# A change to a kernel

A Trainium2 kernel in Tile for eight cores. Each change is traced through the code before it is run; then its result is given, and at the end why.

## The inputs

From the reference program:

~~~python
kernel_name = 'mk_perceiver_d1_seqx_r4_761e1c'
~~~

The reference program's inputs, by name, type and shape, before any split over the cores:

~~~text
x: bfloat16 [2, 256, 256]
ctx_1024: bfloat16 [2, 4096, 256]
L0_xattn_w_q: bfloat16 [256, 256]
L0_xattn_w_kv: bfloat16 [256, 32]
L0_xattn_w_concat: bfloat16 [256, 256]
L0_attn_W_qkv: bfloat16 [256, 3072]
L0_attn_b_qkv: bfloat16 [3072]
L0_attn_W_out: bfloat16 [1024, 256]
L0_attn_b_out: bfloat16 [256]
L0_ffn_gate_w: bfloat16 [16, 256]
L0_ffn_gate_bias: bfloat16 [16]
L0_ffn_Wg: bfloat16 [16, 128, 256]
L0_ffn_Wu: bfloat16 [16, 128, 256]
L0_ffn_Wd: bfloat16 [16, 256, 128]
L0_ffn_Ws_g: bfloat16 [256, 256]
L0_ffn_Ws_u: bfloat16 [256, 256]
L0_ffn_Ws_d: bfloat16 [256, 256]
~~~

## The kernel

This version passes the check below.

~~~python
import concourse.bass as bass
import concourse.tile as tile
from concourse import mybir
from concourse.masks import make_identity
BF = mybir.dt.bfloat16
F32 = mybir.dt.float32
ACT = mybir.ActivationFunctionType
ALU = mybir.AluOpType
AX = mybir.AxisListType
ET = mybir.EngineType
ALL = [list(range(8))]
R8 = ("core_a", "core_b", "hbm")
R4 = ("core_b", "hbm")
def input_shard_spec():
    return {
        "x": ("core_a", R4, None),
        "ctx_1024": ("core_a", R4, None),
        "L0_ffn_Wg": (R8, None, None),
        "L0_ffn_Wu": (R8, None, None),
        "L0_ffn_Wd": (R8, None, None),
        "L0_ffn_Ws_g": (R8, None),
        "L0_ffn_Ws_u": (R8, None),
        "L0_ffn_Ws_d": (R8, None),
    }
VW = 17
WG, WU, WD, WSG, WSU, WSD, WTOT = 0, 512, 1024, 1536, 1600, 1664, 1728
def kernel(tc, ins, outs):
    nc = tc.nc
    V, S, G, T, SP = nc.vector, nc.scalar, nc.gpsimd, nc.tensor, nc.sync
    mm = T.matmul
    with (
        tc.sbuf_pool(name="c", bufs=1) as cp,
        tc.sbuf_pool(name="w", bufs=3) as wp,
        tc.psum_pool(name="ps", bufs=1) as pp,
        tc.manual_schedule(engines={ET.PE, ET.Activation, ET.DVE, ET.Pool, ET.SP}),
    ):
        tiles = {}
        def tl(shape, dt, name):
            if name not in tiles:
                tiles[name] = cp.tile(shape, dt, name=name)
            return tiles[name]
        def bk(bank, name, dt=F32, n=1):
            return pp.tile([128, (512 if dt == F32 else 1024) * n], dt, offset=2048 * bank, name=name)
        x_in = tl([64, 256], BF, "x_in")
        ctx = tl([128, 8, 256], BF, "ctx")
        wq = tl([128, 2, 256], BF, "wq")
        wkv = tl([128, 2, 32], BF, "wkv")
        csrc = ins["ctx_1024"][0].rearrange("(p c) d -> p c d", c=8)
        SP.dma_start(out=x_in[:], in_=ins["x"][0])
        S.dma_start(out=ctx[:, 0:2, :], in_=csrc[:, 0:2, :])
        SP.dma_start(out=wkv[:], in_=ins["L0_xattn_w_kv"].rearrange("(c p) n -> p c n", p=128))
        S.dma_start(out=ctx[:, 2:4, :], in_=csrc[:, 2:4, :])
        SP.dma_start(out=wq[:], in_=ins["L0_xattn_w_q"].rearrange("(c p) n -> p c n", p=128))
        SP.dma_start(out=ctx[:, 4:8, :], in_=csrc[:, 4:8, :])
        wnat = tl([128, 3, 2, 256], BF, "wnat")
        wdn = tl([128, 2, 2, 128], BF, "wdn")
        wsn = tl([32, 3, 256], BF, "wsn")
        SP.dma_start(out=wnat[:, 0], in_=ins["L0_ffn_Wg"].rearrange("e i h -> i e h"))
        SP.dma_start(out=wnat[:, 1], in_=ins["L0_ffn_Wu"].rearrange("e i h -> i e h"))
        for e in range(2):
            SP.dma_start(out=wdn[:, e], in_=ins["L0_ffn_Wd"][e].rearrange("(c p) i -> p c i", p=128))
        for n, nm in enumerate(("g", "u", "d")):
            SP.dma_start(out=wsn[:, n], in_=ins["L0_ffn_Ws_" + nm][:, :])
        wqkv = tl([128, 2, 3072], BF, "wqkv")
        wqs = ins["L0_attn_W_qkv"].rearrange("(c p) n -> p c n", p=128)
        wc = tl([128, 2, 256], BF, "wc")
        wout = tl([128, 8, 256], BF, "wout")
        def kw(par, J):
            return (J // 2) * 4 + par * 2 + J % 2
        def late_loads():
            SP.dma_start(out=wqkv[:, :, 1024:2048], in_=wqs[:, :, 1024:2048])
            for hf in range(2):
                SP.dma_start(out=wc[64 * hf:64 * hf + 64], in_=ins["L0_xattn_w_concat"][128 * hf:128 * hf + 128].rearrange("(t p) n -> p t n", t=2))
            for s_ in range(2):
                for a_ in range(2):
                    SP.dma_start(out=wout[64 * s_:64 * s_ + 64, 4 * a_:4 * a_ + 4, :], in_=ins["L0_attn_W_out"].rearrange("(m s a d) n -> s a d m n", s=2, a=2, d=64)[s_, a_])
            SP.dma_start(out=wqkv[:, :, 0:1024], in_=wqs[:, :, 0:1024])
            SP.dma_start(out=wqkv[:, :, 2048:3072], in_=wqs[:, :, 2048:3072])
        bq = tl([128, 8], BF, "bq")
        bv = tl([128, 8], BF, "bv")
        bo = tl([1, 256], BF, "bo")
        gw = tl([16, 256], BF, "gw")
        gb = tl([1, 16], BF, "gb")
        bqkv = ins["L0_attn_b_qkv"]
        with nc.allow_non_contiguous_dma(reason="small bias"):
            SP.dma_start(out=bq[:], in_=bqkv[0:1024].rearrange("(k p) -> p k", p=128))
            for s_ in range(2):
                for a_ in range(2):
                    SP.dma_start(out=bv[64 * s_:64 * s_ + 64, 4 * a_:4 * a_ + 4], in_=bqkv[2048:3072].rearrange("(m s a d) -> s a d m", s=2, a=2, d=64)[s_, a_])
        SP.dma_start(out=bo[:], in_=ins["L0_attn_b_out"].rearrange("(o n) -> o n", o=1))
        SP.dma_start(out=gw[:], in_=ins["L0_ffn_gate_w"][:, :])
        SP.dma_start(out=gb[:], in_=ins["L0_ffn_gate_bias"].rearrange("(o n) -> o n", o=1))
        zer = tl([128, 512], BF, "zer")
        V.memset(zer[:], 0.0)
        mhalf = tl([128, 64], F32, "mhalf")
        ident = tl([128, 128], BF, "ident")
        make_identity(nc, ident[:])
        G.memset(mhalf[:], -0.5)
        mask = tl([64, 4], BF, "mask")
        G.memset(mask[:], 1.0)
        G.affine_select(out=mask[:], in_=mask[:], compare_op=ALU.is_ge, fill=0.0, base=0, pattern=[[-16, 4]], channel_multiplier=1)
        G.affine_select(out=mask[:], in_=mask[:], compare_op=ALU.is_ge, fill=0.0, base=15, pattern=[[16, 4]], channel_multiplier=-1)
        pay = tl([128, 1024 + 8 * VW], BF, "pay")
        PA = 256 + 8 * VW
        Qbd = tl([128, 2, 4, 128], BF, "Qbd")
        two_ones, two_qs = 1.0019378662109375, -3.7617454528808594
        V.memset(Qbd[64:128].rearrange("p a b c -> p (a b c)").bitcast(F32), two_qs)
        V.memset(pay[64:128, 0:256].bitcast(F32), two_ones)
        V.memset(pay[64:128, PA:PA + 768].bitcast(F32), two_ones)
        def kcol(ch):
            return ch * 128 if ch < 2 else PA + (ch - 2) * 128
        pv = pay[:, 256:PA].rearrange("p (c v) -> p c v", v=VW)
        G.memset(pv[:, :, 16:17], 1.0)
        onesm = tl([128, 128], BF, "onesm")
        G.memset(onesm[:], 1.0 / 256)
        ones1 = tl([1, 64], BF, "ones1")
        G.memset(ones1[:], 1.0)
        vs = tl([128, 2, 16, 65], BF, "vs")
        G.memset(vs[:, :, :, 64:65], 1.0)
        idx = tl([64, 16], F32, "idx")
        G.iota(idx[:], pattern=[[1, 16]], base=0, channel_multiplier=0, allow_small_or_imprecise_dtypes=True)
        m60 = tl([128, 1], F32, "m60")
        G.memset(m60[:], -60.0)
        tinyx = tl([1, 8, VW], BF, "tinyx")
        G.memset(tinyx[:], 0.0)
        G.memset(tinyx[:, :, 16:17], 1e-37)
        tinys = tl([128, 4, 65], BF, "tinys")
        G.memset(tinys[:], 0.0)
        G.memset(tinys[:, :, 64:65], 1e-37)
        ones128 = tl([128, 128], BF, "ones128")
        G.memset(ones128[:], 1.0)
        onesb = tl([1, 128], BF, "onesb")
        G.memset(onesb[:], 1.0)
        g8 = tl([64, 8], F32, "g8")
        G.memset(g8[:], -1e30)
        def pe_warm(dst, n):
            for _ in range(n):
                mm(dst, lhsT=zer[:, 0:128], rhs=zer[:, 0:dst.shape[-1]], start=True, stop=True, skip_group_check=True)
        wz = bk(4, "wz")
        pe_warm(wz[:, 0:512], 6)
        st = tl([64, 6], F32, "st")
        mv = tl([64, 2], F32, "mv")
        V.bn_stats(out=st[:], in_=x_in[:])
        V.bn_aggr(out=mv[:], in_=st[:])
        ve = tl([64, 1], F32, "ve")
        V.tensor_scalar(out=ve[:], in0=mv[:, 1:2], scalar1=1e-5, scalar2=None, op0=ALU.add)
        rs = tl([64, 1], F32, "rs")
        G.tensor_tensor(out=rs[:], in0=ve[:], in1=mhalf[0:64, 0:1], op=ALU.pow)
        xn = tl([64, 256], BF, "xn")
        V.tensor_scalar(out=xn[:], in0=x_in[:], scalar1=mv[:, 0:1], scalar2=rs[:], op0=ALU.subtract, op1=ALU.mult)
        wk8 = tl([128, 2, 4, 16], BF, "wk8")
        V.tensor_copy(wk8[:], wkv[:, :, 0:16].rearrange("p c (o d) -> p c o d", o=1).to_broadcast([128, 2, 4, 16]))
        ctxT = tl([128, 2, 1024], BF, "ctxT")
        def ctx_T(p, eng, bank):
            ps = bk(bank, f"cps{p}", BF)
            for k in range(2):
                for c in range(2):
                    T.transpose(ps[:, (c * 2 + k) * 128:(c * 2 + k + 1) * 128], ctx[:, 2 * p + k, c * 128:(c + 1) * 128], ident[:])
            eng(ctxT[:, :, p * 256:(p + 1) * 256], ps[:, 0:512].rearrange("p (c k) -> p c k", c=2))
        def ctx_K(p, eng, bank):
            ps = bk(bank, f"kps{p}")
            for c in range(2):
                mm(ps[0:64, 0:256], lhsT=wk8[:, c].rearrange("p a b -> p (a b)"), rhs=ctxT[:, c, p * 256:(p + 1) * 256], start=(c == 0), stop=(c == 1))
            eng(pay[0:64, kcol(2 * p):kcol(2 * p) + 256], ps[0:64, 0:256])
        vps_ = [None]
        def ctx_V(p):
            for ch in (2 * p, 2 * p + 1):
                for c in range(2):
                    mm(vps_[0][:, ch * 16:(ch + 1) * 16], lhsT=ctxT[:, c, ch * 128:(ch + 1) * 128], rhs=wkv[:, c, 16:32], start=(ch == 0 and c == 0), stop=(c == 1), skip_group_check=True)
        ctx_T(0, S.copy, 0)
        pe_warm(wz[:, 0:256], 1)
        ctx_T(1, S.copy, 1)
        tps = bk(5, "tps1", BF)
        for c in range(2):
            T.transpose(tps[:, c * 64:(c + 1) * 64], xn[:, c * 128:(c + 1) * 128], ident[0:64, 0:64])
        xnT = tl([128, 2, 64], BF, "xnT")
        V.tensor_copy(xnT[:].rearrange("p c f -> p (c f)"), tps[:, 0:128])
        pe_warm(wz[:, 0:256], 1)
        qps = bk(6, "qps")
        for ht in range(4):
            for c in range(2):
                mm(qps[0:64, ht * 64:(ht + 1) * 64], lhsT=wq[:, c, ht * 64:(ht + 1) * 64], rhs=xnT[:, c, :], start=(c == 0), stop=(c == 1))
        ctx_K(0, S.copy, 7)
        for hf in range(2):
            V.tensor_tensor(
                out=Qbd[0:64, hf],
                in0=qps[0:64, hf * 128:(hf + 1) * 128].rearrange("p (o q) -> p o q", o=1).to_broadcast([64, 4, 128]),
                in1=mask[:].rearrange("p (b o) -> p b o", o=1).to_broadcast([64, 4, 128]), op=ALU.mult,
            )
        ko = [tl([128, PA], BF, f"koa{j}") for j in range(3)], [tl([128, 768], BF, f"kob{j}") for j in range(3)]
        for j in range(3):
            G.memset(ko[1][j][64:128, :].bitcast(F32), two_ones)
        order = [(0, c) for c in range(8)] + [(j, c) for j in (1, 2, 3) for c in range(2)] + [(j, c) for j in (1, 2, 3) for c in range(2, 8)]
        ops_ = [None]
        NIT = 32
        def kt(i, n=128):
            s_, ch = order[i]
            return pay[0:n, kcol(ch):kcol(ch) + 128] if s_ == 0 else (ko[0][s_ - 1][0:n, ch * 128:(ch + 1) * 128] if ch < 2 else ko[1][s_ - 1][0:n, (ch - 2) * 128:(ch - 1) * 128])
        def vt(i):
            s_, ch = order[i]
            return pv[:, ch, :] if s_ == 0 else ko[0][s_ - 1][:, 256 + ch * VW:256 + (ch + 1) * VW]
        sps, Pt = {}, {}
        units = [[(0, 0), (1, 0)], [(0, 1), (1, 1)]] + [[(c, 0), (c, 1)] for c in range(2, NIT)]
        def do_S(i):
            if i >= NIT:
                pe_warm(bk(6, f"wz{i}"), 2 if i == NIT else 1)
                return
            sps[i] = bk(2 * (i % 2), f"sps{i}", F32, 2)
            for u, (c, hf) in enumerate(units[i]):
                mm(sps[i][:, u * 512:(u + 1) * 512], lhsT=kt(c), rhs=Qbd[:, hf].rearrange("p a b -> p (a b)"), start=True, stop=True)
        def do_exp(i):
            Pt[i] = wp.tile([128, 1024], BF, name=f"P{i}", tag="P", bufs=7)
            S.activation(Pt[i][:], sps[i][:], ACT.Exp, scale=0.25)
        def ops_floor():
            mm(ops_[0][:, 0:8 * VW], lhsT=onesb[:], rhs=tinyx[:].rearrange("p a b -> p (a b)"), start=True, stop=False, skip_group_check=True)
        def do_PV(i):
            for u, (c, hf) in enumerate(units[i]):
                for rb in range(4):
                    j = hf * 4 + rb
                    mm(
                        ops_[0][:, j * VW:(j + 1) * VW], lhsT=Pt[i][:, (u * 4 + rb) * 128:(u * 4 + rb + 1) * 128], rhs=vt(c),
                        start=False, stop=(i == NIT - 1), skip_group_check=True,
                    )
        ctx_K(1, S.copy, 5)
        do_S(0)
        ctx_T(2, V.tensor_copy, 7)
        do_S(1)
        ctx_T(3, V.tensor_copy, 5)
        vps_[0] = bk(4, "vps_")
        ctx_V(0)
        ctx_V(1)
        do_exp(0)
        do_S(2)
        ctx_K(2, V.tensor_copy, 6)
        do_exp(1)
        do_S(3)
        ctx_K(3, V.tensor_copy, 7)
        ctx_V(2)
        ctx_V(3)
        V.tensor_copy(pv[:, :, 0:16], vps_[0][:, 0:128].rearrange("p (k v) -> p k v", v=16))
        ops_[0] = bk(4, "ops")
        tb = [0]
        def pt(name, dt=BF):
            tb[0] ^= 1
            return bk(5 + tb[0], name, dt)
        bg = {}
        def at(i):
            def deco(f):
                bg.setdefault(i, []).append(f)
                return f
            return deco
        every_a = tl([128, 8, PA], BF, "every_a")
        every_b = tl([64, 8, 768], BF, "every_b")
        def gather(dst, src, nm):
            with tc.collective(replica_groups=ALL, shared_outs=[dst], sems=1) as cc:
                n = cc.remote_dma_broadcast_einops(dst, src, remote_sem=cc.sems[0], repeat="R p f -> S p R f")
                cc.wait_inc(cc.sems[0], n, acquire=[dst])
        slots = {}
        @at(0)
        def _():
            with tc.collective(replica_groups=ALL, shared_outs=[every_a[:], every_b[:]], sems=2) as cc:
                n = cc.remote_dma_broadcast_einops(every_a[:], pay[:, 0:PA], remote_sem=cc.sems[0], repeat="R p f -> S p R f")
                m = cc.remote_dma_broadcast_einops(every_b[:], pay[0:64, PA:], remote_sem=cc.sems[1], repeat="R p f -> S p R f")
                G.memset(wqkv[0:1, 0, 1024:1026], 0.0)
                cc.wait_inc(cc.sems[0], n, acquire=[every_a[:]])
                cc.wait_inc(cc.sems[1], m, acquire=[every_b[:]])
            late_loads()
        @at(1)
        def _():
            pid = V.partition_id()
            for j in range(3):
                slots[j] = V.snap((pid // 4) * 4 + (pid + (j + 1)) % 4)
            slots["b"] = V.snap((pid // 4) * 4)
        def take(j, b):
            ev = every_b if b else every_a
            V.tensor_copy((ko[1][j][0:64] if b else ko[0][j][:]).rearrange("p (o f) -> p o f", o=1), ev[:, bass.ds(slots[j], 1), :])
        for j in range(3):
            at(5)(lambda j=j: take(j, 0))
            at(11)(lambda j=j: take(j, 1))
        wt = tl([128, WTOT], BF, "wt")
        wall = tl([128, 8, WTOT], BF, "wall")
        def wtr(m, off):
            ps = pt(f"wps{m}")
            for e in range(2):
                for c in range(2):
                    k = e * 2 + c
                    T.transpose(ps[:, k * 128:(k + 1) * 128], wnat[:, m, e, c * 128:(c + 1) * 128] if m < 2 else wdn[:, e, c, :], ident[:])
            V.tensor_copy(wt[:, off:off + 512], ps[:, 0:512])
        at(6)(lambda: wtr(0, WG))
        at(8)(lambda: wtr(1, WU))
        at(10)(lambda: wtr(2, WD))
        wsT = tl([128, 2, 2, 256], BF, "wsT")
        @at(12)
        def _():
            ps = pt("wps3")
            for n in range(3):
                for c in range(2):
                    k = n * 2 + c
                    T.transpose(ps[:, k * 32:(k + 1) * 32], wsn[:, n, c * 128:(c + 1) * 128], ident[0:32, 0:32])
            V.tensor_copy(wt[:, WSG:WSG + 192], ps[:, 0:192])
            gather(wall[:], wt[:], "w")
            for m, off in ((0, WSG), (1, WSU)):
                for c in range(2):
                    G.tensor_copy(wsT[:, m, c, :].rearrange("p (r f) -> p r f", r=8), wall[:, :, off + c * 32:off + c * 32 + 32])
        wkT = tl([128, 8, 256], BF, "wkT")
        def wk_tr(J):
            ps = pt(f"wk{J}")
            for jj in range(2):
                j = J * 2 + jj
                for c in range(2):
                    T.transpose(ps[:, (jj * 2 + c) * 128:(jj * 2 + c + 1) * 128], wqkv[:, c, 1024 + j * 128:1024 + (j + 1) * 128], ident[:])
            V.tensor_scalar(out=wkT[:, 2 * J:2 * J + 2, :].rearrange("p a b -> p (a b)"), in0=ps[:, 0:512], scalar1=0.125, scalar2=None, op0=ALU.mult)
        for J in range(4):
            at(20 + 2 * J)(lambda J=J: wk_tr(J))
        xc = tl([64, 256], F32, "xc")
        xch = tl([64, 256], BF, "xch")
        xcl = tl([64, 256], BF, "xcl")
        wcc = tl([128, 2, 256], BF, "wcc")
        woutc = tl([128, 8, 256], BF, "woutc")
        boc = tl([1, 256], BF, "boc")
        wmean = tl([128, 10], F32, "wmean")
        bmean = tl([1, 1], F32, "bmean")
        @at(9)
        def _():
            V.tensor_scalar(out=xc[:], in0=x_in[:], scalar1=mv[:, 0:1], scalar2=None, op0=ALU.subtract)
            V.tensor_copy(xch[:], xc[:])
            V.tensor_tensor(out=xcl[:], in0=xc[:], in1=xch[:], op=ALU.subtract)
        bqx = tl([128, 8, 64], BF, "bqx")
        at(15)(lambda: V.tensor_copy(bqx[:], bq[:].rearrange("p (j o) -> p j o", o=1).to_broadcast([128, 8, 64])))
        @at(16)
        def _():
            V.reduce_sum(out=wmean[:, 0:2], in_=wc[:], axis=AX.X)
            V.tensor_scalar(out=wmean[:, 0:2], in0=wmean[:, 0:2], scalar1=1.0 / 256, scalar2=None, op0=ALU.mult)
            for t in range(2):
                V.tensor_scalar(out=wcc[:, t], in0=wc[:, t], scalar1=wmean[:, t:t + 1], scalar2=None, op0=ALU.subtract)
        def wo_mean(k4):
            V.reduce_sum(out=wmean[:, 2 + k4 * 4:6 + k4 * 4], in_=wout[:, 4 * k4:4 * k4 + 4], axis=AX.X)
            V.tensor_scalar(out=wmean[:, 2 + k4 * 4:6 + k4 * 4], in0=wmean[:, 2 + k4 * 4:6 + k4 * 4], scalar1=1.0 / 256, scalar2=None, op0=ALU.mult)
            for k in range(4 * k4, 4 * k4 + 4):
                V.tensor_scalar(out=woutc[:, k], in0=wout[:, k], scalar1=wmean[:, 2 + k:3 + k], scalar2=None, op0=ALU.subtract)
        at(17)(lambda: wo_mean(0))
        at(19)(lambda: wo_mean(1))
        acc = [None]
        gwT = tl([128, 2, 16], F32, "gwT")
        gb5 = tl([64, 16], F32, "gb5")
        id32 = tl([128, 128], F32, "id32")
        ident32 = id32[0:64, 0:64]
        wmb = tl([128, 10], BF, "wmb")
        bmb = tl([1, 1], BF, "bmb")
        cm = tl([64, 1], F32, "cm")
        gwc = tl([16, 256], F32, "gwc")
        gm1 = tl([16, 1], F32, "gm1")
        @at(2)
        def _():
            V.reduce_sum(out=bmean[:], in_=bo[:], axis=AX.X)
            V.tensor_scalar(out=bmean[:], in0=bmean[:], scalar1=1.0 / 256, scalar2=None, op0=ALU.mult)
            V.tensor_scalar(out=boc[:], in0=bo[:], scalar1=bmean[:], scalar2=None, op0=ALU.subtract)
            V.tensor_copy(id32[:], ident[:])
            V.tensor_copy(bmb[:], bmean[:])
            V.reduce_sum(out=gm1[:], in_=gw[:], axis=AX.X)
            V.tensor_scalar(out=gm1[:], in0=gm1[:], scalar1=1.0 / 256, scalar2=None, op0=ALU.mult)
            V.tensor_scalar(out=gwc[:], in0=gw[:], scalar1=gm1[:], scalar2=None, op0=ALU.subtract)
        def acc_start():
            acc[0] = bk(7, "acc")
            a = acc[0]
            for c in range(2):
                mm(a[:, c * 64:(c + 1) * 64], lhsT=xch[:, c * 128:(c + 1) * 128], rhs=ident[0:64, 0:64], start=(c == 0), stop=False, skip_group_check=True)
            for c in range(2):
                mm(a[:, c * 64:(c + 1) * 64], lhsT=xcl[:, c * 128:(c + 1) * 128], rhs=ident[0:64, 0:64], start=False, stop=False, skip_group_check=True)
        def const_c(ks):
            for k in ks:
                for c in range(2):
                    mm(acc[0][:, c * 64:(c + 1) * 64], lhsT=woutc[:, k, c * 128:(c + 1) * 128], rhs=bv[:, k:k + 1].to_broadcast([128, 64]), start=False, stop=False, skip_group_check=True)
        at(23)(lambda: V.tensor_copy(wmb[:], wmean[:]))
        @at(28)
        def _():
            ps = pt("cmp", F32)
            for k in range(8):
                mm(ps[0:64, 0:1], lhsT=bv[:, k:k + 1].to_broadcast([128, 64]), rhs=wmb[:, 2 + k:3 + k], start=(k == 0), stop=False)
            mm(ps[0:64, 0:1], lhsT=ones1[:], rhs=bmb[:], start=False, stop=True)
            V.tensor_scalar(out=cm[:], in0=ps[0:64, 0:1], scalar1=mv[:, 0:1], scalar2=None, op0=ALU.add)
        @at(14)
        def _():
            ps = pt("gwp", F32)
            for c in range(2):
                T.transpose(ps[:, c * 16:(c + 1) * 16], gwc[:, c * 128:(c + 1) * 128], ident32[0:16, 0:16])
            mm(ps[0:64, 32:48], lhsT=ones1[:], rhs=gb[:], start=True, stop=True, skip_group_check=True)
            V.tensor_scalar(out=gwT[:].rearrange("p a b -> p (a b)"), in0=ps[:, 0:32], scalar1=0.5, scalar2=None, op0=ALU.mult)
            V.scalar_tensor_tensor(out=gb5[:], in0=idx[:], scalar=-2.0 ** -22, in1=ps[0:64, 32:48], op0=ALU.mult, op1=ALU.add)
            V.tensor_scalar(out=gb5[:], in0=gb5[:], scalar1=0.5, scalar2=None, op0=ALU.add)
        x1ps_ = [None]
        def x1_start():
            x1ps_[0] = bk(5, "x1ps")
            for c in range(2):
                mm(x1ps_[0][:, c * 64:(c + 1) * 64], lhsT=xch[:, c * 128:(c + 1) * 128], rhs=ident[0:64, 0:64], start=(c == 0), stop=False, skip_group_check=True)
        epsr = tl([1, 64], F32, "epsr")
        one_f = tl([1, 64], F32, "one_f")
        G.memset(epsr[:], 256e-5)
        G.memset(one_f[:], 1.0)
        for i in range(NIT):
            if i > 1:
                do_exp(i)
                do_S(i + 2)
            if i == 3:
                ops_floor()
            for k in ((), (), (), (0, 1), (2, 3), (4, 5))[i] if i < 6 else (i,):
                do_PV(k)
            for f in bg.get(i, ()):
                f()
        x3 = tl([64, 256], BF, "x3")
        okall = tl([128, 8, 8], BF, "okall")
        flag = tl([64, 1], mybir.dt.int32, "flag")
        negones = tl([8, 128], BF, "negones")
        G.memset(negones[:], -1.0)
        def true_max(ssb, Ps):
            mx = tl([128, 8], F32, "mx")
            for b in range(8):
                ps = bk(4 + b % 2, f"tmx{b}")
                for kc_ in range(2):
                    T.transpose(ps[:, kc_ * 128:(kc_ + 1) * 128], ssb[:, kc_, b * 128:(b + 1) * 128], id32[:])
                V.tensor_reduce(out=mx[:, b:b + 1], in_=ps[:, 0:256], op=ALU.max, axis=AX.X)
            mB = bk(0, "mB", F32, 2)
            for b in range(8):
                mm(mB[:, b * 128:(b + 1) * 128], lhsT=mx[:, b:b + 1].to_broadcast([128, 128]), rhs=id32[:], start=True, stop=True)
            for kc_ in range(2):
                V.tensor_tensor(out=ssb[:, kc_, :], in0=ssb[:, kc_, :], in1=mB[:], op=ALU.subtract)
                S.activation(Ps[:, kc_, :], ssb[:, kc_, :], ACT.Exp)
        def slow_cross():
            segs = [(pay[0:64, 0:256], pay[0:64, PA:PA + 768])] + [(ko[0][j][0:64, 0:256], ko[1][j][0:64, :]) for j in range(3)]
            mx4 = tl([128, 8, 4], F32, "mx4")
            for j in range(8):
                hf, rb = divmod(j, 4)
                for g4 in range(4):
                    ps = bk(2 * (g4 % 2), f"mx{j}{g4}", F32, 2)
                    qb = Qbd[0:64, hf, rb, :]
                    sa, sb = segs[g4]
                    for lo, r in ((0, sa), (256, sb[:, 0:256]), (512, sb[:, 256:768])):
                        mm(ps[:, lo:lo + r.shape[-1]], lhsT=qb, rhs=r, start=True, stop=True, skip_group_check=True)
                    V.tensor_reduce(out=mx4[:, j, g4:g4 + 1], in_=ps[:], op=ALU.max, axis=AX.X)
            mxb = tl([128, 8], BF, "mxb")
            V.tensor_reduce(out=mxb[:], in_=mx4[:], op=ALU.max, axis=AX.X)
            mtp = bk(6, "mtp", BF)
            T.transpose(mtp[0:8, 0:128], mxb[:], ident[:])
            mT = tl([8, 128], BF, "mT")
            V.tensor_copy(mT[:], mtp[0:8, 0:128])
            maug = tl([8, 8, 128], BF, "maug")
            V.tensor_tensor(out=maug[:], in0=mT[:].rearrange("p (o q) -> p o q", o=1).to_broadcast([8, 8, 128]), in1=ident[0:8, 0:8].rearrange("p (j o) -> p j o", o=1).to_broadcast([8, 8, 128]), op=ALU.mult)
            mflat = maug[:].rearrange("p a b -> p (a b)")
            ops_[0] = bk(4, "ops2")
            ops_floor()
            for i in range(NIT):
                ps = bk(2 * (i % 2), f"ss{i}", F32, 2)
                for hf in range(2):
                    o = ps[:, hf * 512:(hf + 1) * 512]
                    mm(o, lhsT=kt(i, 64), rhs=Qbd[0:64, hf].rearrange("p a b -> p (a b)"), start=True, stop=False)
                    mm(o, lhsT=negones[:], rhs=mflat[:, hf * 512:(hf + 1) * 512], start=False, stop=True)
                P = wp.tile([128, 1024], BF, name=f"PS{i}", tag="P", bufs=7)
                S.activation(P[:], ps[:], ACT.Exp, scale=0.25)
                for j in range(8):
                    mm(ops_[0][:, j * VW:(j + 1) * VW], lhsT=P[:, j * 128:(j + 1) * 128], rhs=vt(i), start=False, stop=(i == NIT - 1), skip_group_check=True)
        def warm(n):
            for _ in range(n):
                mm(acc[0][:, 450:512], lhsT=zer[:, 0:128], rhs=zer[:, 0:62], start=False, stop=False, skip_group_check=True)
        def tail(slow):
            x1_start()
            x1ps = x1ps_[0]
            acc_start()
            a = acc[0]
            pe_warm(bk(6, "wz6")[:, 0:256], 2)
            o3 = ops_[0][:, 0:8 * VW].rearrange("p (j v) -> p j v", v=VW)
            rdall = tl([128, 16, 1], F32, "rdall")
            rden = rdall[:, 0:8]
            V.reciprocal(rden, o3[:, :, 16:17])
            on = tl([128, 8, 16], BF, "on")
            V.tensor_tensor(out=on[:], in0=o3[:, :, 0:16], in1=rden.to_broadcast([128, 8, 16]), op=ALU.mult)
            ps = bk(6, "otp", BF)
            T.transpose(ps[:, 0:128], on[:].rearrange("p a b -> p (a b)"), ident[:])
            for c in range(2):
                mm(a[:, c * 64:(c + 1) * 64], lhsT=boc[:, c * 128:(c + 1) * 128], rhs=ones1[:], start=False, stop=False, skip_group_check=True)
            warm(8)
            oT = tl([128, 128], BF, "oT")
            V.tensor_copy(oT[:], ps[:, 0:128])
            for c in range(2):
                for t in range(2):
                    mm(x1ps[:, c * 64:(c + 1) * 64], lhsT=wcc[:, t, c * 128:(c + 1) * 128], rhs=oT[:, t * 64:(t + 1) * 64], start=False, stop=(t == 1), skip_group_check=True)
            x1T = tl([128, 2, 64], BF, "x1T")
            V.tensor_copy(x1T[:].rearrange("p a b -> p (a b)"), x1ps[:, 0:128])
            ev2 = tl([128, 8, 128], BF, "ev2")
            gather(ev2[:], x1T[:].rearrange("p a b -> p (a b)"), "x1")
            const_c((0, 1, 2, 3))
            vps = bk(6, "vps")
            mm(vps[0:64, 0:64], lhsT=one_f[:], rhs=epsr[:], start=True, stop=False)
            for c in range(2):
                mm(vps[0:64, 0:64], lhsT=x1T[:, c, :], rhs=x1T[:, c, :], start=False, stop=(c == 1))
            veb = tl([64, 1], F32, "veb")
            gsc = tl([64, 64], F32, "gsc")
            V.scalar_tensor_tensor(out=gsc[:], in0=vps[0:64, 0:64], scalar=1.0 / 256, in1=ident32[:], op0=ALU.mult, op1=ALU.mult, accum_out=veb[:])
            rq = tl([64, 1], F32, "rq")
            G.tensor_tensor(out=rq[:], in0=veb[:], in1=mhalf[0:64, 0:1], op=ALU.pow)
            q2 = bk(4, "q2")
            for j in range(8):
                for c in range(2):
                    mm(q2[:, j * 64:(j + 1) * 64], lhsT=wqkv[:, c, j * 128:(j + 1) * 128], rhs=x1T[:, c, :], start=(c == 0), stop=(c == 1))
            q2s = tl([128, 512], F32, "q2s")
            S.copy(q2s[:], q2[:])
            const_c((4, 5, 6, 7))
            warm(3)
            rBp = bk(5, "rBp")
            mm(rBp[:, 0:64], lhsT=rq[:].to_broadcast([64, 128]), rhs=ident32[:], start=True, stop=True)
            for c in range(2):
                for t in range(2):
                    mm(a[:, c * 64:(c + 1) * 64], lhsT=wcc[:, t, c * 128:(c + 1) * 128], rhs=oT[:, t * 64:(t + 1) * 64], start=False, stop=False, skip_group_check=True)
            xT = tl([128, 2, 4, 64], BF, "xT")
            V.tensor_copy(xT[:].rearrange("p c r f -> p r c f"), ev2[:, bass.ds(slots["b"], 4), :].rearrange("p r (c f) -> p r c f", c=2))
            sqk = tl([128, 2, 4, 64], BF, "sqk")
            G.tensor_tensor(out=sqk[:], in0=xT[:], in1=xT[:], op=ALU.mult)
            QS = tl([128, 8, 64], BF, "QS")
            QR = tl([128, 8, 64], BF, "QR")
            for hf in range(2):
                sl = slice(4 * hf, 4 * hf + 4)
                V.tensor_tensor(out=QR[:, sl], in0=q2s[:, hf * 256:(hf + 1) * 256].rearrange("p (j q) -> p j q", j=4), in1=rBp[:, 0:64].rearrange("p (o q) -> p o q", o=1).to_broadcast([128, 4, 64]), op=ALU.mult)
            for hf in range(2):
                sl = slice(4 * hf, 4 * hf + 4)
                V.tensor_tensor(out=QS[:, sl], in0=QR[:, sl], in1=bqx[:, sl], op=ALU.add)
            def xk(c, kc_):
                return xT[:, c, 2 * kc_:2 * kc_ + 2, :].rearrange("p r f -> p (r f)")
            def v_mm(kc_, half, bank, cs=(0, 1), vp=None):
                if vp is None:
                    vp = bk(bank, f"v{kc_}{half}")
                for c in cs:
                    mm(vp[:], lhsT=xk(c, kc_), rhs=wqkv[:, c, 2048 + half * 512:2048 + (half + 1) * 512], start=(c == 0), stop=(c == 1))
                return vp
            def v_out(vp, kc_, half, act):
                o, i_ = vs[:, kc_, half * 8:(half + 1) * 8, 0:64], vp[:].rearrange("p (h d) -> p h d", d=64)
                if act:
                    S.activation(o, i_, ACT.Copy, scale=rk[:, kc_:kc_ + 1])
                else:
                    V.tensor_scalar(out=o, in0=i_, scalar1=rk[:, kc_:kc_ + 1], scalar2=None, op0=ALU.mult)
            vp00 = v_mm(0, 0, 6)
            vp01 = v_mm(0, 1, 4)
            gps = [[bk(0, "g00"), bk(1, "g01")], [bk(2, "g10"), bk(3, "g11")]]
            Gs = tl([128, 2, 1024], BF, "Gs")
            def g_mm(c):
                for j in range(8):
                    for hp in range(2):
                        mm(
                            gps[c][hp][:, j * 64:(j + 1) * 64],
                            lhsT=wkT[64 * hp:64 * hp + 64, j, c * 128:(c + 1) * 128],
                            rhs=QS[64 * hp:64 * hp + 64, j, :], start=True, stop=True, skip_group_check=True,
                        )
            g_mm(0)
            vkp = a[:, 448:450]
            for kc_ in range(2):
                for c in range(2):
                    mm(vkp[:, kc_:kc_ + 1], lhsT=sqk[:, c, 2 * kc_:2 * kc_ + 2, :].rearrange("p r f -> p (r f)"), rhs=onesm[:, 0:1], start=False, stop=(c == 1), skip_group_check=True)
            g_mm(1)
            vp10 = v_mm(1, 0, 5, (0,))
            vk = tl([128, 2], F32, "vk")
            rk = tl([128, 2], F32, "rk")
            S.copy(Gs[:, 0, 0:512], gps[0][0][:])
            V.tensor_copy(Gs[:, 0, 512:1024], gps[0][1][:])
            V.tensor_scalar(out=vk[:], in0=vkp[:, 0:2], scalar1=1e-5, scalar2=None, op0=ALU.add)
            G.tensor_tensor(out=rk[:], in0=vk[:], in1=mhalf[:, 0:2], op=ALU.pow)
            S.copy(Gs[:, 1, 0:512], gps[1][0][:])
            V.tensor_copy(Gs[:, 1, 512:1024], gps[1][1][:])
            Ps = tl([128, 2, 1024], BF, "Ps")
            ssb = tl([128, 2, 1024], F32, "ssb") if slow else None
            s20 = bk(0, "s20", F32, 2)
            s2 = [[s20[:, 0:512], s20[:, 512:1024]], [bk(2, "s210")[:], bk(3, "s211")[:]]]
            def s_mm(kc_, halves=(0, 1)):
                for c in range(2):
                    for half in halves:
                        mm(s2[kc_][half], lhsT=xk(c, kc_), rhs=Gs[:, c, half * 512:(half + 1) * 512], start=(c == 0), stop=(c == 1))
            def s_out(kc_, src, cs):
                if slow:
                    S.activation(ssb[:, kc_, cs], src, ACT.Copy, scale=rk[:, kc_:kc_ + 1])
                else:
                    S.activation(Ps[:, kc_, cs], src, ACT.Exp, scale=rk[:, kc_:kc_ + 1], bias=m60[:])
            s_mm(0)
            v_out(vp00, 0, 0, False)
            v_out(vp01, 0, 1, False)
            s_out(0, s20[:], slice(0, 1024))
            s_mm(1, (0,))
            v_mm(1, 0, 5, (1,), vp10)
            vp11 = v_mm(1, 1, 6)
            s_mm(1, (1,))
            s_out(1, s2[1][0], slice(0, 512))
            s_out(1, s2[1][1], slice(512, 1024))
            v_out(vp10, 1, 0, False)
            v_out(vp11, 1, 1, False)
            if slow:
                true_max(ssb, Ps)
            o2 = tl([128, 8, 64], BF, "o2")
            rd2 = rdall[:, 8:16].rearrange("p (a j) o -> p a j o", a=2)
            o2T = tl([128, 4, 128], BF, "o2T")
            opt = [bk(0, "op0"), bk(1, "op1")]
            def pv2(aa, kc_):
                for jj in range(4):
                    for par in range(2):
                        col = jj * 65
                        pc = aa * 512 + (par * 4 + jj) * 64
                        mm(opt[aa][64 * par:64 * par + 64, col:col + 65], lhsT=Ps[:, kc_, pc:pc + 64], rhs=vs[:, kc_, 2 * (par * 4 + jj) + aa, :], start=False, stop=(kc_ == 1), skip_group_check=True)
            def o2_out(aa, rec=True):
                opv = opt[aa][:, 0:260].rearrange("p (j v) -> p j v", v=65)
                if rec:
                    V.reciprocal(rd2[:, aa], opv[:, :, 64:65])
                V.tensor_tensor(out=o2[:, 4 * aa:4 * aa + 4, :], in0=opv[:, :, 0:64], in1=rd2[:, aa].to_broadcast([128, 4, 64]), op=ALU.mult)
            def o2_T(aa, eng):
                ps = bk(2 + aa, f"o2t{aa}", BF)
                for J in range(2 * aa, 2 * aa + 2):
                    T.transpose(ps[:, (J % 2) * 128:(J % 2 + 1) * 128], o2[:, 2 * J:2 * J + 2, :].rearrange("p a b -> p (a b)"), ident[:])
                eng(o2T[:, 2 * aa:2 * aa + 2, :].rearrange("p a b -> p (a b)"), ps[:, 0:256])
            def o2_proj(aa):
                for J in range(2 * aa, 2 * aa + 2):
                    for par in range(2):
                        for c in range(2):
                            mm(a[:, c * 64:(c + 1) * 64], lhsT=woutc[:, kw(par, J), c * 128:(c + 1) * 128], rhs=o2T[:, J, par * 64:(par + 1) * 64], start=False, stop=(J == 3 and par == 1), skip_group_check=True)
            rowb = bk(6, "rowb")
            def mean2(Js):
                for J in Js:
                    for par in range(2):
                        mm(rowb[0:64, 256:257], lhsT=o2T[:, J, par * 64:(par + 1) * 64], rhs=wmb[:, 2 + kw(par, J):3 + kw(par, J)], start=False, stop=False, skip_group_check=True)
            def fill(n):
                for _ in range(n):
                    mm(rowb[:, 384:512], lhsT=zer[:, 0:128], rhs=zer[:, 0:128], start=False, stop=False, skip_group_check=True)
            for aa in range(2):
                mm(opt[aa][:, 0:260], lhsT=ones128[:], rhs=tinys[:].rearrange("p a b -> p (a b)"), start=True, stop=False, skip_group_check=True)
                pv2(aa, 0)
            pv2(0, 1)
            o2_out(0)
            mm(rowb[:, 384:512], lhsT=zer[:, 0:128], rhs=zer[:, 0:128], start=True, stop=False, skip_group_check=True)
            fill(3)
            pv2(1, 1)
            o2_T(0, S.copy)
            o2_out(1)
            dsl = tl([1, 1], F32, "dsl")
            S.activation(dsl[:], g8[0:1, 0:1], ACT.Silu)
            fill(3)
            o2_proj(0)
            o2_T(1, V.tensor_copy)
            fill(4)
            o2_proj(1)
            for t in range(2):
                mm(rowb[0:64, 256:257], lhsT=oT[:, t * 64:(t + 1) * 64], rhs=wmb[:, t:t + 1], start=False, stop=False, skip_group_check=True)
            mean2((0, 1, 2, 3))
            if not slow:
                ok1 = tl([128, 16], F32, "ok1")
                ok2 = tl([128, 16], F32, "ok2")
                okb = tl([128, 8], BF, "okb")
                rf = rdall[:].rearrange("p a b -> p (a b)")
                G.tensor_scalar(out=ok1[:], in0=rf, scalar1=1e-34, scalar2=None, op0=ALU.is_ge)
                G.tensor_scalar(out=ok2[:], in0=rf, scalar1=1e29, scalar2=None, op0=ALU.is_le)
                G.tensor_tensor(out=ok1[:], in0=ok1[:], in1=ok2[:], op=ALU.mult)
                G.tensor_tensor(out=okb[:], in0=ok1[:, 0:8], in1=ok1[:, 8:16], op=ALU.mult)
                gather(okall[:], okb[:], "ok")
            x2f = tl([128, 2, 64], F32, "x2f")
            x2b = tl([128, 2, 64], BF, "x2b")
            S.copy(x2b[:].rearrange("p a b -> p (a b)"), a[:, 0:128])
            V.tensor_copy(x2f[:].rearrange("p a b -> p (a b)"), a[:, 0:128])
            gq = [bk(0, "gq0"), bk(1, "gq1")]
            lg = bk(2, "lg")
            var = bk(3, "var")
            mm(var[0:64, 0:64], lhsT=one_f[:], rhs=epsr[:], start=True, stop=False)
            for c in range(2):
                mm(var[0:64, 0:64], lhsT=x2b[:, c, :], rhs=x2b[:, c, :], start=False, stop=(c == 1))
            for c in range(2):
                mm(lg[0:64, 0:16], lhsT=x2f[:, c, :], rhs=gwT[:, c, :], start=(c == 0), stop=(c == 1))
            for c in range(2):
                T.transpose(rowb[0:64, c * 128:(c + 1) * 128], x2f[:, c, :], id32[:])
            fill(3)
            ve2 = tl([64, 1], F32, "ve2")
            V.scalar_tensor_tensor(out=gsc[:], in0=var[0:64, 0:64], scalar=1.0 / 256, in1=ident32[:], op0=ALU.mult, op1=ALU.mult, accum_out=ve2[:])
            r2 = tl([64, 1], F32, "r2")
            G.tensor_tensor(out=r2[:], in0=ve2[:], in1=mhalf[0:64, 0:1], op=ALU.pow)
            th = tl([64, 16], F32, "th")
            S.activation(th[:], lg[0:64, 0:16], ACT.Tanh, scale=r2[:])
            r2B = bk(7, "r2B")
            mm(r2B[:, 0:64], lhsT=r2[:].to_broadcast([64, 128]), rhs=ident32[:], start=True, stop=True)
            if not slow:
                mm(rowb[0:64, 257:321], lhsT=onesm[:, 0:64], rhs=okall[:].rearrange("p a b -> p (a b)"), start=False, stop=True, skip_group_check=True)
                oks = tl([64, 64], BF, "oks")
                okm = tl([64, 1], F32, "okm")
                S.activation(oks[:], rowb[0:64, 257:321], ACT.Copy, accum_out=okm[:])
                G.tensor_scalar(out=flag[:], in0=okm[:], scalar1=32.0 - 1.0 / 512, scalar2=None, op0=ALU.is_lt)
            r2p = tl([64, 1], F32, "r2p")
            G.tensor_scalar(out=r2p[:], in0=r2[:], scalar1=1.0, scalar2=None, op0=ALU.add)
            x2T = tl([128, 2, 64], BF, "x2T")
            V.tensor_tensor(out=x2T[:], in0=x2f[:], in1=r2B[:, 0:64].rearrange("p (o q) -> p o q", o=1).to_broadcast([128, 2, 64]), op=ALU.mult)
            sfc = tl([64, 16], F32, "sfc")
            V.scalar_tensor_tensor(out=sfc[:], in0=th[:], scalar=0.5, in1=gb5[:], op0=ALU.mult, op1=ALU.add)
            s4 = sfc[:].rearrange("p (g e) -> p g e", e=4)
            pr = tl([64, 4, 6], F32, "pr")
            V.tensor_tensor(out=pr[:, :, 0:2], in0=s4[:, :, 0:2], in1=s4[:, :, 2:4], op=ALU.add)
            V.tensor_tensor(out=pr[:, :, 2:5], in0=s4[:, :, 0:3], in1=s4[:, :, 1:4], op=ALU.add)
            V.tensor_tensor(out=pr[:, :, 5:6], in0=s4[:, :, 0:1], in1=s4[:, :, 3:4], op=ALU.add)
            sc = tl([64, 16], F32, "sc")
            V.tensor_scalar(out=sc[:], in0=th[:], scalar1=0.5, scalar2=0.5, op0=ALU.mult, op1=ALU.add)
            V.tensor_reduce(out=g8[:, 0:4], in_=pr[:], op=ALU.max, axis=AX.X)
            gm = tl([64, 8], F32, "gm")
            V.max(out=gm[:], in_=g8[:])
            pen = tl([64, 4], F32, "pen")
            V.tensor_scalar(out=pen[:], in0=g8[:, 0:4], scalar1=gm[:, 1:2], scalar2=-1e30, op0=ALU.is_lt, op1=ALU.mult)
            msk = tl([64, 16], F32, "msk")
            V.tensor_tensor(out=msk[:].rearrange("p (g e) -> p g e", e=4), in0=s4, in1=pen[:].rearrange("p (g o) -> p g o", o=1).to_broadcast([64, 4, 4]), op=ALU.add)
            em = tl([64, 8], F32, "em")
            V.max(out=em[:], in_=msk[:])
            cw = tl([64, 16], F32, "cw")
            sm = tl([64, 1], F32, "sm")
            V.scalar_tensor_tensor(out=cw[:], in0=msk[:], scalar=em[:, 3:4], in1=sc[:], op0=ALU.is_ge, op1=ALU.mult, accum_out=sm[:])
            V.tensor_scalar(out=sm[:], in0=sm[:], scalar1=1e-20, scalar2=None, op0=ALU.add)
            V.reciprocal(sm[:], sm[:])
            cwb = tl([64, 16], BF, "cwb")
            V.tensor_scalar(out=cwb[:], in0=cw[:], scalar1=sm[:], scalar2=2.5, op0=ALU.mult, op1=ALU.mult)
            mean = tl([64, 1], F32, "mean")
            x2s = tl([64, 256], F32, "x2s")
            S.activation(mean[:], rowb[0:64, 256:257], ACT.Identity, bias=cm[:])
            sg = tl([128, 1152], BF, "sg")
            uu = tl([128, 1152], BF, "uu")
            gu = tl([128, 1024], BF, "gu")
            hh = tl([128, 1152], BF, "hh")
            shp = bk(7, "shp")
            uq = [bk(4, "uq0"), bk(5, "uq1")]
            def proj(e):
                for m, off in ((0, WG), (1, WU)):
                    if e < 16:
                        dst = (gq, uq)[m][e // 8][:, (e % 8) * 64:(e % 8 + 1) * 64]
                    else:
                        dst = shp[:, m * 128 + (e - 16) * 64:m * 128 + (e - 15) * 64]
                    for c in range(2):
                        o = off + (e % 2) * 256 + c * 128
                        lt = wall[:, e // 2, o:o + 128] if e < 16 else wsT[:, m, c, (e - 16) * 128:(e - 15) * 128]
                        mm(dst, lhsT=lt, rhs=x2T[:, c, :], start=(c == 0), stop=(c == 1))
            ORD = (0, 2, 1, 3)
            for q4 in ORD:
                for e in range(4 * q4, 4 * q4 + 4):
                    proj(e)
                cs = slice(q4 * 256, (q4 + 1) * 256)
                ls = slice((q4 % 2) * 256, (q4 % 2 + 1) * 256)
                S.activation(sg[:, cs], gq[q4 // 2][:, ls], ACT.Silu)
                S.copy(uu[:, cs], uq[q4 // 2][:, ls])
            cwp = [bk(2, "cwp0"), bk(3, "cwp1")]
            for e in range(16):
                mm(cwp[e // 8][:, (e % 8) * 64:(e % 8 + 1) * 64], lhsT=cwb[:, e:e + 1].to_broadcast([64, 128]), rhs=ident[0:64, 0:64], start=True, stop=True)
            proj(16)
            proj(17)
            S.activation(sg[:, 1024:1152], shp[:, 0:128], ACT.Silu)
            S.copy(uu[:, 1024:1152], shp[:, 128:256])
            S.activation(x2s[:], rowb[0:64, 0:256], ACT.Identity, scale=r2p[:], bias=mean[:])
            yp = bk(0, "yp")
            k = 0
            def down(e):
                nonlocal k
                if e < 16:
                    rt = wall[:, e // 2, WD + (e % 2) * 256:WD + (e % 2) * 256 + 256]
                else:
                    rt = wall[:, :, WSD + (e - 16) * 32:WSD + (e - 16) * 32 + 32]
                for d in range(2):
                    r = rt[:, d * 128:(d + 1) * 128] if e < 16 else rt[:, 4 * d:4 * d + 4]
                    mm(yp[64 * d:64 * d + 64, 0:128], lhsT=hh[:, e * 64:(e + 1) * 64], rhs=r, start=(k == 0), stop=(k == 17), skip_group_check=True)
                k += 1
            def gated(q4):
                cs = slice(q4 * 256, (q4 + 1) * 256)
                V.tensor_tensor(out=gu[:, cs], in0=sg[:, cs], in1=uu[:, cs], op=ALU.mult)
            def weighted(q4):
                cs = slice(q4 * 256, (q4 + 1) * 256)
                V.tensor_tensor(out=hh[:, cs], in0=gu[:, cs], in1=cwp[q4 // 2][:, (q4 % 2) * 256:(q4 % 2 + 1) * 256], op=ALU.mult)
                for e in range(4 * q4, 4 * q4 + 4):
                    down(e)
            for q4 in ORD[:3]:
                gated(q4)
            weighted(ORD[0])
            gated(ORD[3])
            weighted(ORD[1])
            weighted(ORD[2])
            V.tensor_tensor(out=hh[:, 1024:1152], in0=sg[:, 1024:1152], in1=uu[:, 1024:1152], op=ALU.mult)
            down(16)
            down(17)
            weighted(ORD[3])
            if not slow:
                bad = nc.values_load(flag[0:1, 0:1], engines=(ET.PE, ET.Activation, ET.DVE, ET.Pool), min_val=0, max_val=1, skip_runtime_bounds_check_because="a comparison result, 0 or 1")
            for d in range(2):
                V.tensor_tensor(out=x3[:, d * 128:(d + 1) * 128], in0=yp[64 * d:64 * d + 64, 0:128], in1=x2s[:, d * 128:(d + 1) * 128], op=ALU.add)
            return None if slow else bad
        bad = tail(False)
        with tc.If(bad != 0, preferred_fallthrough_block=False):
            slow_cross()
            tail(True)
        fin = tl([64, 8, 256], BF, "fin")
        gather(fin[:], x3[:], "fin")
        SP.dma_start(out=outs[0].rearrange("b (r p) f -> p (b r) f", p=64), in_=fin[:])
~~~

## The check

Each version is built for the chip and then run in the instruction-level simulator with its race detector on. The run must end, and the outputs must be finite and agree with the reference within bounds. A version can fail by a data race, a semaphore race, a deadlock, NaN or inf, wrong values, a read of memory that it has not written, or a refusal by the build. The simulator fills memory that was never written with NaN and refuses most reads of bytes that still belong to an earlier tile. Tile gives a tile its slot at its first write; tiles of one tag take their slots in the order in which the code first writes them, while other ready work may be reordered; a deadlock over slots is found when the kernel is built.

## Change 1, to the kernel above

~~~diff
--- before.py
+++ after.py
@@ -203,9 +203,9 @@
         units = [[(0, 0), (1, 0)], [(0, 1), (1, 1)]] + [[(c, 0), (c, 1)] for c in range(2, NIT)]
         def do_S(i):
             if i >= NIT:
-                pe_warm(bk(6, f"wz{i}"), 2 if i == NIT else 1)
+                pe_warm(bk(7, f"wz{i}"), 1 if i == NIT + 2 else 2)
                 return
-            sps[i] = bk(2 * (i % 2), f"sps{i}", F32, 2)
+            sps[i] = bk(2 * (i % 3), f"sps{i}", F32, 2)
             for u, (c, hf) in enumerate(units[i]):
                 mm(sps[i][:, u * 512:(u + 1) * 512], lhsT=kt(c), rhs=Qbd[:, hf].rearrange("p a b -> p (a b)"), start=True, stop=True)
         def do_exp(i):
@@ -225,24 +225,22 @@
         do_S(0)
         ctx_T(2, V.tensor_copy, 7)
         do_S(1)
-        ctx_T(3, V.tensor_copy, 5)
-        vps_[0] = bk(4, "vps_")
+        ctx_T(3, V.tensor_copy, 4)
+        vps_[0] = bk(6, "vps_")
         ctx_V(0)
         ctx_V(1)
         do_exp(0)
+        ctx_K(2, V.tensor_copy, 7)
         do_S(2)
-        ctx_K(2, V.tensor_copy, 6)
         do_exp(1)
         do_S(3)
         ctx_K(3, V.tensor_copy, 7)
         ctx_V(2)
         ctx_V(3)
         V.tensor_copy(pv[:, :, 0:16], vps_[0][:, 0:128].rearrange("p (k v) -> p k v", v=16))
-        ops_[0] = bk(4, "ops")
-        tb = [0]
+        ops_[0] = bk(6, "ops")
         def pt(name, dt=BF):
-            tb[0] ^= 1
-            return bk(5 + tb[0], name, dt)
+            return bk(7, name, dt)
         bg = {}
         def at(i):
             def deco(f):
@@ -275,8 +273,8 @@
             ev = every_b if b else every_a
             V.tensor_copy((ko[1][j][0:64] if b else ko[0][j][:]).rearrange("p (o f) -> p o f", o=1), ev[:, bass.ds(slots[j], 1), :])
         for j in range(3):
-            at(5)(lambda j=j: take(j, 0))
-            at(11)(lambda j=j: take(j, 1))
+            at(4)(lambda j=j: take(j, 0))
+            at(10)(lambda j=j: take(j, 1))
         wt = tl([128, WTOT], BF, "wt")
         wall = tl([128, 8, WTOT], BF, "wall")
         def wtr(m, off):
@@ -400,7 +398,8 @@
         for i in range(NIT):
             if i > 1:
                 do_exp(i)
-                do_S(i + 2)
+            if i > 0:
+                do_S(i + 3)
             if i == 3:
                 ops_floor()
             for k in ((), (), (), (0, 1), (2, 3), (4, 5))[i] if i < 6 else (i,):
@@ -466,14 +465,14 @@
             x1ps = x1ps_[0]
             acc_start()
             a = acc[0]
-            pe_warm(bk(6, "wz6")[:, 0:256], 2)
+            pe_warm(bk(0, "wz6")[:, 0:256], 2)
             o3 = ops_[0][:, 0:8 * VW].rearrange("p (j v) -> p j v", v=VW)
             rdall = tl([128, 16, 1], F32, "rdall")
             rden = rdall[:, 0:8]
             V.reciprocal(rden, o3[:, :, 16:17])
             on = tl([128, 8, 16], BF, "on")
             V.tensor_tensor(out=on[:], in0=o3[:, :, 0:16], in1=rden.to_broadcast([128, 8, 16]), op=ALU.mult)
-            ps = bk(6, "otp", BF)
+            ps = bk(4, "otp", BF)
             T.transpose(ps[:, 0:128], on[:].rearrange("p a b -> p (a b)"), ident[:])
             for c in range(2):
                 mm(a[:, c * 64:(c + 1) * 64], lhsT=boc[:, c * 128:(c + 1) * 128], rhs=ones1[:], start=False, stop=False, skip_group_check=True)
@@ -643,6 +642,7 @@
             for t in range(2):
                 mm(rowb[0:64, 256:257], lhsT=oT[:, t * 64:(t + 1) * 64], rhs=wmb[:, t:t + 1], start=False, stop=False, skip_group_check=True)
             mean2((0, 1, 2, 3))
+            fill(4)
             if not slow:
                 ok1 = tl([128, 16], F32, "ok1")
                 ok2 = tl([128, 16], F32, "ok2")
@@ -667,7 +667,7 @@
                 mm(lg[0:64, 0:16], lhsT=x2f[:, c, :], rhs=gwT[:, c, :], start=(c == 0), stop=(c == 1))
             for c in range(2):
                 T.transpose(rowb[0:64, c * 128:(c + 1) * 128], x2f[:, c, :], id32[:])
-            fill(3)
+            fill(6)
             ve2 = tl([64, 1], F32, "ve2")
             V.scalar_tensor_tensor(out=gsc[:], in0=var[0:64, 0:64], scalar=1.0 / 256, in1=ident32[:], op0=ALU.mult, op1=ALU.mult, accum_out=ve2[:])
             r2 = tl([64, 1], F32, "r2")
~~~

### Trace

1. The diff, in order.
- `do_S`: score tiles rotate over three bank pairs (0-1, 2-3, 4-5). The fillers past `NIT` move from bank 6 to bank 7, with counts 2, 2, 1.
- Prologue: `ctx_T(3)` moves to bank 4, `vps_` to bank 6, `ctx_K(2)` ahead of `do_S(2)` and to bank 7. `ops` moves to bank 6.
- `pt`: always bank 7; `tb` is removed.
- `take`: trips 4 and 10 instead of 5 and 11.
- Main loop: `do_S(i + 3)` from trip 1.
- Tail: `wz6` to bank 0, `otp` to bank 4.
- `fill(4)` added after `mean2`; `fill(3)` becomes `fill(6)`. No SBUF tile, tag or semaphore is added.

2. Prologue banks before the score tiles. `cps0` is in 0, `cps1` in 1, `wz` in 4, `tps1` in 5, `qps` in 6, `kps0` in 7. Then `ctx_K(1, S.copy, 5)` puts `kps1` in 5. `do_S(0)` takes 0-1, whose tenants were copied out by `S.copy`. `cps2` takes 7 after the ScalarE copy of `kps0`. `do_S(1)` takes 2-3, unused until then. `cps3` takes 4: are there later writes to `wz`? Its last use is the `pe_warm(wz[:, 0:256], 1)` before `qps`, so none. `vps_` takes 6: both reads of `qps` are the `Qbd` multiplies, written earlier. Each new tenant waits only on accesses written before it.

3. `ctx_K(2, V.tensor_copy, 7)` now precedes `do_S(2)`. It reads `ctxT` columns 512 to 767, written by the copy of `cps2`, and writes bank 7, freed by that same copy. `do_S(2)` takes 4-5: `cps3` is read by a vector copy and `kps1` by a scalar copy, both already written. Could the in-order queues form a cycle? VectorE runs copies of `cps2`, `cps3`, `kps2`, `kps3`, then `pv`; TensorE produces these in the same order, and none of those copies needs a later matmul. No cycle. `do_S(2)` uses chunk 2, whose key columns came from `ctx_K(1)`.

4. `do_S(3)`: 3 % 3 = 0, banks 0-1. `sps0` is read by `do_exp(0)`, already written. `ctx_K(3)` goes to 7 behind the copy of `kps2`. `ops` in bank 6 is first written by `ops_floor()` in trip 3; the `pv` copy out of `vps_` is the last access to the former tenant and stands ahead of it. `ops_floor` has `start=True`, covering 136 columns before any `do_PV`.

5. Loop count. The prologue issues 0 to 3; trip 1 issues 4, trip 31 issues 34, so every index from 0 to 31 is made once. Does a new score tile ever overwrite one not yet read? `do_S(i + 3)` shares its pair with tile i. At trip 1 tile 4 follows `do_exp(1)` of the prologue; at trip 2 `do_exp(2)` precedes tile 5 in 4-5; at trip 15 `do_exp(15)` precedes tile 18 in 0-1; at trip 28 `do_exp(28)` precedes tile 31 in 2-3. The exponential always stands first in the code, so the semaphores Tile generates cover the reuse.

6. Key supply, one trip earlier than before. `order[4]` and `order[5]` are local, from `ctx_K(2)`; 6 and 7 come from `ctx_K(3)`. Index 8 is `(1, 0)`, from `ko[0][0]`: it is scored at trip 5, before trip 5's background. `take(j, 0)` now runs at trip 4, so the writer precedes. Index 14 is `(1, 2)`, from `ko[1][0]`: scored at trip 11, with `take(j, 1)` at trip 10. Without the move these would have been reads of unwritten bytes; the move matches exactly. `slots` is set at trip 1, and the collective with its `acquire` is at trip 0.

7. Could TensorE blocking at `do_S(8)` stop the collective? The payload is `pay`, complete from the prologue, and the wait is on GpSimd. `take` at trip 4 blocks VectorE until arrival, but nothing sent needs VectorE after the `pv` copy. The P tag has 7 slots; six tiles (0 to 5) are made by the time PV 4 and 5 are queued at trip 5. `do_exp(7)` needs a slot freed by PV 0, issued in trip 3. `do_exp(6)` needs no reuse. No cycle.

8. `pt` on one bank. Uses at 6, 8, 10, 12, 14, 20, 22, 24, 26 and 28 each write bank 7 and finish with VectorE reads in the same function. Is a tile held across a later `pt`? `wps3` is copied before `gather`; `gwp` is read by three vector instructions before trip 20; `cmp` ends with the write of `cm`. None is held. The fillers 32, 33, 34 at trips 29, 30, 31 follow the `cmp` read, so sharing bank 7 only orders them. They write full 512 columns with zero weights and are read by none.

9. Does anything clear accumulation bits in bank 6 while `ops` gathers? The Trainium skill's PSUM page says a first matmul clears the whole bank's bits on the quadrants it writes. From trip 3 to the tail only `do_PV`, all with `start=False`, writes bank 6: `pt` and the fillers left it. The sum stays intact.

10. Tail banks. `x1ps` in 5 overlies tile 29 (29 % 3 = 2), read by `do_exp(29)`. `acc` in 7 overlies filler 34. `wz6` in 0 overlies tile 30 (pair 0-1), read by `do_exp(30)`. `otp` in 4 overlies tile 29 also. Later `vps` in 6 overlies `ops`, whose two vector reads (`V.reciprocal`, the multiply into `on`) precede. `q2` in 4 overlies `otp`, read by the copy into `oT`. `g00` in 0 overlies `wz6`, a TensorE write only; `g10` and `g11` overlie tile 31 in 2-3, read by `do_exp(31)`.

11. The slow branch puts `ops2` in bank 4, where `otp` now lands. Is `ops2` still wanted then? The transpose reads `on`, which is made after both reads of `o3`; nothing reads `o3` later. `wz6` in bank 0 overlies `ss30`, read by its exponential. `mtp` in 6 is copied to `mT` before `vps`. The reuse holds there too.

12. Added fills. They write zeros at `rowb[:, 384:512]` with `start=False`, after the opening `start=True` matmul. They touch neither column 256 nor 257 to 320, and a non-first matmul clears no bits. Reads of `rowb` by ScalarE come later in code, and these same-bank pairs are serialized by Tile. Operands are the same bf16 `zer`.

13. No fault was found. The riskiest new access is `do_S(8)` at trip 5 reading `ko[0][0]`, closed by `at(4)(lambda j=j: take(j, 0))`; next is `otp` over `ops2`, closed by the multiply into `on`. The forecast is that the version passes.

Verdict before the run: it passes the check (chance of passing: 91 in 100).

### Result

The version passed the check.

## Why change 1 passed

A near version read memory that it had not written, or went out of bounds:

~~~text
concourse.bass_interp.WorkerFailure: Worker process crashed during simulation: 1 (exit code 1), 2 (exit code 1), 3 (exit code 1), 4 (exit code 1), 5 (exit code 1), 6 (exit code 1), 7 (exit code 1), 8 (exit code 1)
Worker 1 raised RuntimeError: Attempt to read data for sbuf tensor koa0_236 (id: 45) accessed memory that's uninitialized
(The other workers' errors are in this exception's `raised`, and on stderr.)
~~~

From that version to this one:

~~~diff
--- before.py
+++ after.py
@@ -274,6 +274,6 @@
             V.tensor_copy((ko[1][j][0:64] if b else ko[0][j][:]).rearrange("p (o f) -> p o f", o=1), ev[:, bass.ds(slots[j], 1), :])
         for j in range(3):
-            at(5)(lambda j=j: take(j, 0))
-            at(11)(lambda j=j: take(j, 1))
+            at(4)(lambda j=j: take(j, 0))
+            at(10)(lambda j=j: take(j, 1))
         wt = tl([128, WTOT], BF, "wt")
         wall = tl([128, 8, WTOT], BF, "wall")
~~~

The risk lies in issuing score tiles one trip earlier. With `do_S(i + 3)`, tile 8 is issued at trip 5. `order[8]` is `(1, 0)`, so `kt(8)` reads `ko[0][0]`, the tile `koa0`. Within a trip `do_S` stands before the loop `for f in bg.get(i, ())`. A `take(0, 0)` registered at trip 5 would therefore be written after that read, so the writer must run by trip 4. `at(4)(lambda j=j: take(j, 0))` puts it there.

The near version kept `at(5)`, and its message reports a read of uninitialized `koa0`. The message names no instruction, but by the printed code tile 8's two matmuls are the only reads of `koa0` ahead of that `take`.

The second line follows likewise: tile 14, `(1, 2)`, reads `kob0` at trip 11, so `take(0, 1)` must run by trip 10. The stop at `koa0` leaves that unshown; leaving `at(11)` alone was not run. In the kernel before the change, `do_S(i + 2)` issued tiles 8 and 14 at trips 6 and 12, after `at(5)` and `at(11)`.

The rule comes from code and message: dependencies follow the written order, so a read written before its first writer sees unwritten memory. PSUM reuse holds because `do_exp(i)` precedes `do_S(i + 3)` on the same bank pair.

On a chip. No chip run of this version is shown, and a pass in the simulator leaves that open.

The trace in hindsight. Step 6 decided it, naming both moved lines and tiles 8 and 14; the near run confirms its `ko[0][0]` half. Three steps contain false words. Step 7: "the wait is on GpSimd". Here `cc.wait_inc` executes nothing and holds no engine; later accesses of the acquired `every_a` and `every_b` wait, first the VectorE copies in `take`. Its conclusion of no cycle stands. Step 8: "`gwp` is read by three vector instructions". Two read it, those writing `gwT` and first writing `gb5`; the third reads only `gb5`. No tile is held longer for that. Step 9: "only `do_PV`" leaves out `ops_floor`, which writes bank 6 in trip 3 with `start=True`. It stands before the first `do_PV`, so the sum is still intact. The pass settles for the simulator the doubts about one-bank `pt`, the three score pairs and `ops` in bank 6. Step 11 concerns the slow arm; no printed result shows whether that arm ran.

To carry over. When a loop issues reads further ahead, recompute for each buffer the trip of its first read and check that its writer stands earlier in the code, counting the order of statements inside one trip.
